# Gated decay linear attention layer with head norm and feed-forward product

A Trainium2 kernel in raw Bass, and a series of changes to it. Each change is traced through the code, then its result is given.

The kernel runs STEPS = 8 steps, each taking one 128-token block of two sequences and treating it as two chunks of 64 tokens. TensorE transposes and projects the normalised input, forms the chunk scores and the state updates, reads the decayed states, and multiplies by the gate, output and feed-forward weights. ScalarE applies the activations and copies PSUM to SBUF, VectorE masks scores, updates states and normalises heads, GPSIMD does elementwise work in SBUF, and the sync engine issues DMAs. Many SBUF operands have two slots chosen by n % 2, while the PSUM banks are reused for several purposes within one step. Hand-placed semaphores order the engines: producers increment counts, and consumers wait for thresholds, most of them computed from the step number.

## The inputs

The reference program's inputs, by name, type and shape:

~~~text
L0_attn_x: float32 [4, 512, 256]
L0_attn_log_decay: float32 [16]
L0_attn_Wq: float32 [256, 256]
L0_attn_Wk: float32 [256, 256]
L0_attn_Wv: float32 [256, 256]
L0_attn_Wo: float32 [256, 256]
L0_attn_Wg1: float32 [256, 16]
L0_attn_Wg2: float32 [16, 256]
L0_attn_norm_w: float32 [256]
L0_ffn_input2: float32 [256, 256]
L0_ffn_scale: float32 []
L0_ffn_scale1: float32 []
~~~

## The kernel

This version passes the check below. Parts that the changes do not touch are left out, as marked.

~~~python
from contextlib import ExitStack
import concourse.bass as bass
from concourse import mybir
F32 = mybir.dt.float32
F32R = mybir.dt.float32r
BF16 = mybir.dt.bfloat16
I32 = mybir.dt.int32
ALU = mybir.AluOpType
ACT = mybir.ActivationFunctionType
AX_X = mybir.AxisListType.X
P = 128
EPS = 1e-5
def layer_kernel(nc, x, log_decay, Wq, Wk, Wv, Wo, Wg1, Wg2, norm_w, W2, scale, scale1, out):
    B, N, D = x.shape
    H = log_decay.shape[0]
    E = D // H
    NB = N // P
    KH = D // P
    HH = H // KH
    C = P // 2
    GR = Wg1.shape[1]
    S = 2
    T = S * P
    W = KH * T
    PAIRS = B // S
    STEPS = PAIRS * NB
    RS_STEPS = 13
# ... lines 28 to 31 left out
    with ExitStack() as ctx:
        def sb(name, shape, dt=F32):
            return ctx.enter_context(nc.sbuf_tensor(name, shape, dt))
        def sem(name):
            return ctx.enter_context(nc.semaphore(name))
# ... lines 37 to 123 left out
        b_s = ctx.enter_context(nc.psum_tensor("b_s", [P, 1024], F32))
        b_o = ctx.enter_context(nc.psum_tensor("b_o", [P, 1024], F32))
        b_x = ctx.enter_context(nc.psum_tensor("b_x", [P, 512], F32))
        b_q = ctx.enter_context(nc.psum_tensor("b_q", [P, 512], F32))
        b_k = ctx.enter_context(nc.psum_tensor("b_k", [P, 512], F32))
        b_v = ctx.enter_context(nc.psum_tensor("b_v", [P, 512], F32))
# ... lines 130 to 223 left out
        def need(eng, s, v):
            if v > 0:
                eng.wait_ge(s, v)
        def known(n):
            return 0 <= n < STEPS
        def pair(n):
            return n % PAIRS
        def pos(n):
            return n // PAIRS
        def x_tiles(n):
            first = S * NB * pair(n) + pos(n)
            return slice(first, first + NB + 1, NB)
        def mids(n):
            return n + 1
        def ends(n):
            return min(n + 1, STEPS - PAIRS)
# ... lines 240 to 243 left out
        def _(sp):
            def load_w(n, w):
                sp.dma_start(w_f32[:, n], w.rearrange("(k p) n -> p k n", p=P)).then_inc(s_w[n], 16)
# ... lines 247 to 258 left out
            for p in range(PAIRS):
                for s in range(S):
                    b = S * p + s
                    sp.dma_start(x_sb[:, b * NB + 1:b * NB + NB, :], x_v[:, b * NB + 1:b * NB + NB, :]).then_inc(s_x[2 + p], 16)
            sp.dma_start(wo_f32[:], Wo.rearrange("(k p) n -> p k n", p=P)).then_inc(s_wo, 16)
            for kk in range(KH):
# ... lines 265 to 269 left out
            for s in range(S):
                sp.wait_ge(s_lasty, s + 1)
                sp.dma_start(out_v[:, last.start + NB * s, :], y[:, (STEPS - 1) % 2, s]).then_inc(s_laststored, 16)
            sp.wait_ge(s_stored[0], 16 * (STEPS // 2))
            sp.wait_ge(s_stored[1], 16 * (STEPS // 2 - 1))
            sp.wait_ge(s_laststored, 16 * S)
        @block.gpsimd
        def _(pool):
            g = nc.gpsimd
            def norm_factors(n):
                u = n % 2
                pool.wait_ge(s_mv, n + 1)
                g.tensor_tensor(var_eps[:], mean_var[:, u, :, 1], eps_col[:], ALU.add).then_inc(s_ve, 1)
                g.tensor_tensor(neg_mean[:], mean_var[:, u, :, 0], minus_one[:], ALU.mult).then_inc(s_ve, 1)
                pool.wait_ge(s_ve, 3 * n + 1)
                need(pool, s_xn, n - 1)
                g.tensor_tensor(rstd[:, u], var_eps[:], minus_half[:], ALU.pow).then_inc(s_ve, 1)
                pool.wait_ge(s_ve, 3 * n + 3)
                g.tensor_tensor(shift[:, u], neg_mean[:], rstd[:, u], ALU.mult).then_inc(s_shift, 1)
            def round_y(n):
                pool.wait_ge(s_e4, n + 1)
                g.tensor_tensor(e4_sum[:], e4_y[:, n % 2], e4_magic[:], ALU.add).then_inc(s_e4sum, 1)
                pool.wait_ge(s_e4sum, n + 1)
                need(pool, s_xqT, n)
                g.tensor_tensor(e4_q[:], e4_sum[:], e4_magic[:], ALU.subtract).then_inc(s_e4q, 1)
            def decay_q(n):
                pool.wait_ge(s_q, n + 1)
                need(pool, s_ops, n - 1)
                g.tensor_tensor(qd[:, n % 2].rearrange("p k (s t) -> p k s t", s=S), q_silu[:].rearrange("p k (s t) -> p k s t", s=S),
                                q_decay[:].unsqueeze(2).broadcast_to([P, KH, S, P]), ALU.mult).then_inc(s_qd, 1)
            def decay_k(n):
                pool.wait_ge(s_k, n + 1)
                need(pool, s_u, n - 1)
                g.tensor_tensor(kd[:, n % 2].rearrange("p s (h e) -> p s h e", h=H), k_nat[:].rearrange("p s (h e) -> p s h e", h=H),
                                k_decay[:].unsqueeze(1).unsqueeze(3).broadcast_to([P, S, H, E]), ALU.mult).then_inc(s_kd, 1)
            def keep_own(dst, src):
                return g.tensor_tensor(dst.rearrange("p k s (b e) -> p (k s) b e", b=2), src.rearrange("p k s (b e) -> p (k s) b e", b=2),
                                       head_parity[:].unsqueeze(1).unsqueeze(3).broadcast_to([P, KH * S, 2, E]), ALU.mult)
            def own_state_mid(n):
                pool.wait_ge(s_mid, mids(n))
                need(pool, s_ops, n - 1)
                keep_own(own_mid[:, n % 2], state_mid[:, pair(n)]).then_inc(s_ownmid, 1)
            def own_state_end(n):
                if pos(n) == NB - 1:
                    return
                pool.wait_ge(s_end, ends(n))
                need(pool, s_ops, n - PAIRS + 1)
                keep_own(own_end[:, pos(n) % 2, pair(n)], state_end[:, pair(n)]).then_inc(s_ownend, 1)
            def add_x(n):
                pool.wait_ge(s_sg, n + 1)
                need(pool, s_stored[n % 2], 16 * (n // 2))
                g.tensor_tensor(y[:, n % 2], sg[:].rearrange("p (s d) -> p s d", s=S), x_sb[:, x_tiles(n), :], ALU.add).then_inc(s_y, 1)
            g.iota(pos_row[:], pattern=[[0, 2], [1, C]], base=1, channel_multiplier=0, allow_small_or_imprecise_dtypes=True).then_inc(s_pool, 1)
            g.iota(lag[:], pattern=[[1, C]], base=0, channel_multiplier=-1, allow_small_or_imprecise_dtypes=True).then_inc(s_pool, 1)
            g.iota(pos_col64[:], pattern=[[0, 1]], base=2 * C - 1, channel_multiplier=-1, allow_small_or_imprecise_dtypes=True).then_inc(s_pool, 1)
            g.memset(minus_half[:], -0.5)
            g.memset(minus_one[:], -1.0)
# ... lines 327 to 339 left out
            g.affine_select(out=own_head[:], in_=ones_row[:], compare_op=ALU.is_ge, fill=0.0, base=0,
                            pattern=[[-E, HH]], channel_multiplier=1).then_inc(s_pool, 1)
            pool.wait_ge(s_pool, 10)
            g.affine_select(out=own_head[:], in_=own_head[:], compare_op=ALU.is_ge, fill=0.0, base=E - 1,
                            pattern=[[E, HH]], channel_multiplier=-1).then_inc(s_pool, 1)
            norm_factors(0)
            g.memset(wg1_a[:].bitcast(F32), 0.0).then_inc(s_pool, 1)
            g.memset(wg1_b[:].bitcast(F32), 0.0).then_inc(s_pool, 1)
            g.memset(head_sum[:], 0.0).then_inc(s_pool, 1)
            g.memset(wg2_stack[:].bitcast(F32), 0.0).then_inc(s_pool, 1)
            g.memset(v_par[:, 0], 0.0).then_inc(s_pool, 1)
            norm_factors(1)
            pool.wait_ge(s_shift, 2)
# ... lines 353 to 361 left out
            decay_q(0)
            g.memset(v_par[:, 1], 0.0).then_inc(s_pool, 1)
            pool.wait_ge(s_w2q, 3)
            g.tensor_tensor(w2_m[:], w2_y[:], w2_f32[:], ALU.add).then_inc(s_w2sum, 1)
# ... lines 366 to 385 left out
        def _(act):
            a = nc.scalar
            def normalise(n):
                u = n % 2
                act.wait_ge(s_shift, n + 1)
                need(act, s_xTps, n - 1)
                tiles = x_tiles(n)
                a.activation(xn[:, u, 0], x_sb[:, tiles.start, :], ACT.Identity, bias=shift[:, u, 0:1], scale=rstd[:, u, 0:1])
                a.activation(xn[:, u, 1], x_sb[:, tiles.start + NB, :], ACT.Identity, bias=shift[:, u, 1:2],
                             scale=rstd[:, u, 1:2]).then_inc(s_xn, 1)
            def high_xT(n):
                act.wait_ge(s_xTps, n + 1)
                need(act, s_vps, n - 1)
                a.activation(xT_hi[:, n % 2], ps_xT, ACT.Copy).then_inc(s_xThi, 1)
            def scale_y(n):
                act.wait_ge(s_xTlo, n + 1)
                need(act, s_e4sum, n - 1)
                a.activation(e4_y[:, n % 2].rearrange("p (k t) -> p k t", k=KH), ps_xT, ACT.Copy, scale=scales[:, 0:1]).then_inc(s_y4, 1)
            def silu_q(n):
                act.wait_ge(s_qps, n + 1)
                need(act, s_qd, n)
                a.activation(q_silu[:], ps_q, ACT.Silu).then_inc(s_q, 1)
            def silu_q_parity(n):
                need(act, s_score, n - 1)
                for par in range(2):
                    a.activation(q_par[:, n % 2, par], ps_q, ACT.Silu, scale=head_parity[:, par:par + 1]).then_inc(s_qpar, 1)
            def find_over(n):
                act.wait_ge(s_e4q, n + 1)
                act.wait_ge(s_probs, 4 * max(n, 1))
                need(act, s_ffn, n - 1)
                need(act, s_xqT, n)
                a.activation(ps_over, e4_q[:], ACT.Copy, scale=E4_OVER).then_inc(s_over, 1)
            def silu_k(n):
                act.wait_ge(s_kps, n + 1)
                need(act, s_kTps, n)
                need(act, s_kd, n)
                a.activation(k_nat[:], ps_k, ACT.Silu).then_inc(s_k, 1)
            def silu_v(n):
                act.wait_ge(s_vps, n + 1)
                need(act, s_ops, n - 1)
                dst = v_par[:, n % 2].rearrange("p (q c) -> p q c", q=2)[:, :, 0:W].rearrange("p q (a b e) -> p q a b e", a=H, b=2)[:, :, :, 0, :]
                src = b_v[:].rearrange("p (a b e) -> p b a e", a=H, b=2)
                a.activation(dst, src, ACT.Silu).then_inc(s_v, 1)
            def high_g1(n):
                act.wait_ge(s_g1ps, n + 1)
                need(act, s_gateps, n)
                a.activation(g1T[:], ps_g1T, ACT.Copy).then_inc(s_g1hi, 1)
            def gate(n):
                act.wait_ge(s_gateps, n + 1)
                need(act, s_og, n - 1)
                dst = gate_tanh[:, n % 2].rearrange("p c (z t) -> p z c t", z=KH * S)
                src = ps_gate.rearrange("p k (s c t) -> p (k s) c t", s=S, c=2)
                a.activation(dst, src, ACT.Tanh, scale=0.5).then_inc(s_gate, 1)
            def silu_ffn(n):
                act.wait_ge(s_ffnps, n + 1)
                need(act, s_sg, n - 2)
                a.activation(ffn_silu[:, n % 3], ps_score[0], ACT.Silu, scale=descale[:, 0:1]).then_inc(s_ffn, 1)
            def copy_kT(n):
                act.wait_ge(s_kTps, n + 1)
                need(act, s_score, n - 1)
                a.activation(kT[:, n % 2], ps_kT, ACT.Copy).then_inc(s_kT, 1)
            def square_o(n):
                act.wait_ge(s_og, n + 1)
                need(act, s_sum, n)
                a.activation(og_sq[:], og[:], ACT.Square).then_inc(s_sq, 1)
            def high_w(n):
                act.wait_ge(s_w[n], 16)
                a.activation(w_hi[:, n], w_f32[:, n], ACT.Copy).then_inc(s_whi, 1)
            act.wait_ge(s_pool, 4)
            a.activation(table_load[:, 0:1], eps_col[:, 0:1], ACT.Exp)
            high_w(0)
            high_w(1)
            high_w(2)
            normalise(0)
            act.wait_ge(s_dvec, 1)
# ... lines 461 to 522 left out
        def _(dve):
            v = nc.vector
            def stats(n):
                dve.wait_ge(s_x[n] if n < PAIRS else s_x[2 + pair(n)], 16 if n < PAIRS else 32)
                tiles = x_tiles(n)
                for s in range(S):
                    v.bn_stats(bn6[:, s], x_sb[:, tiles.start + NB * s, :]).then_inc(s_bn, 1)
                need(dve, s_shift, n - 1)
                for s in range(S):
                    dve.wait_ge(s_bn, S * n + s + 1)
                    mv = v.bn_aggr(mean_var[:, n % 2, s], bn6[:, s])
                mv.then_inc(s_mv, 1)
            def low_xT(n):
                dve.wait_ge(s_xThi, n + 1)
                need(dve, s_vps, n - 1)
                v.tensor_tensor(xT_lo[:, n % 2], ps_xT, xT_hi[:, n % 2].bitcast(F32), ALU.subtract).then_inc(s_xTlo, 1)
            def exponent(n):
                dve.wait_ge(s_y4, n + 1)
                v.tensor_scalar(e4_exp[:].bitcast(I32), e4_y[:, n % 2].bitcast(I32), 0x7F800000, None, ALU.bitwise_and).then_inc(s_exp, 1)
            def magic(n):
                dve.wait_ge(s_exp, n + 1)
                need(dve, s_e4q, n)
                v.tensor_scalar(e4_magic[:], e4_exp[:], E4_MIN, E4_MAGIC, ALU.max, ALU.mult).then_inc(s_e4, 1)
            def put_nan(n):
                dve.wait_ge(s_over, n + 1)
                need(dve, s_ffnps, n - 1)
                v.scalar_tensor_tensor(out=xqT[:, n % 2].rearrange("p k t -> p (k t)"), in0=ps_over, scalar=0.0, in1=e4_q[:],
                                       op0=ALU.mult, op1=ALU.add).then_inc(s_xqT, 1)
            def low_g1(n):
                dve.wait_ge(s_g1hi, n + 1)
                v.tensor_tensor(g1T[32:64], ps_g1T[32:64], g1T[32:64].bitcast(F32), ALU.subtract).then_inc(s_g1lo, 1)
            def mask(n, r):
                dve.wait_ge(s_score, n + 1)
                need(dve, s_ops, n)
                v.tensor_tensor(probs[:, r], ps_score[r].rearrange("p (s z) -> p s z", s=S),
                                decay_mask[:, r].unsqueeze(1).broadcast_to([P, S, 4 * C]), ALU.mult).then_inc(s_probs, 1)
            def add_state_mid(n):
                p = pair(n)
                dve.wait_ge(s_u, n + 1)
                need(dve, s_ownmid, n - PAIRS + 1)
                if pos(n) == 0:
                    v.tensor_copy(state_mid[:, p], ps_u[:, 0]).then_inc(s_mid, 1)
                else:
                    dve.wait_ge(s_end, ends(n - PAIRS))
                    for half in range(KH):
                        st = v.scalar_tensor_tensor(out=state_mid[:, p, half], in0=state_end[:, p, half], scalar=chunk_decay[:, half:half + 1],
                                                    in1=ps_u[:, 0, half], op0=ALU.mult, op1=ALU.add)
                    st.then_inc(s_mid, 1)
            def add_state_end(n):
                if pos(n) == NB - 1:
                    return
                p = pair(n)
                dve.wait_ge(s_mid, mids(n))
                need(dve, s_ownend, n - PAIRS + 1)
                for half in range(KH):
                    st = v.scalar_tensor_tensor(out=state_end[:, p, half], in0=state_mid[:, p, half], scalar=chunk_decay[:, half:half + 1],
                                                in1=ps_u[:, 1, half], op0=ALU.mult, op1=ALU.add)
                st.then_inc(s_end, 1)
            def gate_o(n):
                dve.wait_ge(s_ops, n + 1)
                dve.wait_ge(s_gate, n + 1)
                need(dve, s_sq, n)
                need(dve, s_on, n)
                v.scalar_tensor_tensor(out=og[:], in0=gate_tanh[:, n % 2], scalar=1.0, in1=ps_o,
                                       op0=ALU.add, op1=ALU.mult).then_inc(s_og, 1)
            def rsqrt(n):
                dve.wait_ge(s_sum, n + 1)
                v.tensor_scalar(rs_var, ps_sum, 2.0 / E, 4.0 * EPS, ALU.mult, ALU.add).then_inc(s_rs, 1)
                dve.wait_ge(s_rs, RS_STEPS * n + 1)
                v.tensor_scalar(og_rs[:].bitcast(I32), rs_var.bitcast(I32), -0.5, float(0x5F3759DF), ALU.mult, ALU.add).then_inc(s_rs, 1)
                for m in range(3):
                    dve.wait_ge(s_rs, RS_STEPS * n + 3 * m + 2)
                    v.scalar_tensor_tensor(out=rs_half, in0=og_rs[:], scalar=-0.5, in1=rs_var, op0=ALU.mult, op1=ALU.mult).then_inc(s_rs, 1)
                    dve.wait_ge(s_rs, RS_STEPS * n + 3 * m + 3)
                    v.tensor_tensor(rs_err, rs_half, og_rs[:], ALU.mult).then_inc(s_rs, 1)
                    dve.wait_ge(s_rs, RS_STEPS * n + 3 * m + 4)
                    v.scalar_tensor_tensor(out=og_rs[:] if m < 2 else rs_full, in0=rs_err, scalar=1.5, in1=og_rs[:],
                                           op0=ALU.add, op1=ALU.mult).then_inc(s_rs, 1)
                dve.wait_ge(s_rs, RS_STEPS * n + 11)
                v.tensor_copy(rs_hi[:], rs_full).then_inc(s_rs, 1)
                dve.wait_ge(s_rs, RS_STEPS * n + 12)
                v.scalar_tensor_tensor(out=rs_pair, in0=rs_hi[:].bitcast(F32), scalar=head_parity[:, 1:2], in1=rs_full,
                                       op0=ALU.mult, op1=ALU.subtract).then_inc(s_rs, 1)
                dve.wait_ge(s_rs, RS_STEPS * n + 13)
                need(dve, s_rsps, n)
                v.tensor_tensor(rs_spread[:], rs_pair.unsqueeze(1).broadcast_to([P, 4, C]),
                                own_block[:].unsqueeze(2).broadcast_to([P, 4, C]), ALU.mult).then_inc(s_spread, 1)
            def head_norm(n):
                dve.wait_ge(s_rsps, n + 1)
                dve.wait_ge(s_og, n + 1)
                need(dve, s_outps, S * n)
                v.tensor_tensor(on[:].rearrange("p k (s c t) -> p (k s) c t", s=S, c=2), og[:].rearrange("p c (z t) -> p z c t", z=KH * S),
                                ps_rs.rearrange("p k (s c t) -> p (k s) c t", s=S, c=2), ALU.mult).then_inc(s_on, 1)
            def product_last(s):
                n = STEPS - 1
                dve.wait_ge(s_outps, n * S + s + 1)
                dve.wait_ge(s_ffn, n + 1)
                dve.wait_ge(s_y, n)
                cols = slice(s * D, s * D + D)
                v.tensor_tensor(sg[:, cols], ps_last[s], ffn_silu[:, n % 3, cols], ALU.mult).then_inc(s_lastsg, 1)
            def add_x_last(s):
                n = STEPS - 1
                dve.wait_ge(s_lastsg, s + 1)
                dve.wait_ge(s_stored[n % 2], 16 * (n // 2))
                v.tensor_tensor(y[:, n % 2, s], sg[:, s * D:s * D + D], x_sb[:, x_tiles(n).start + NB * s, :], ALU.add).then_inc(s_lasty, 1)
            def product(n):
                dve.wait_ge(s_outps, S * (n + 1))
                dve.wait_ge(s_ffn, n + 1)
                need(dve, s_y, n)
                v.tensor_tensor(sg[:], b_q[:], ffn_silu[:, n % 3], ALU.mult).then_inc(s_sg, 1)
            def low_w(n):
                dve.wait_ge(s_whi, n + 1)
                v.tensor_tensor(w_lo[:, n], w_f32[:, n], w_hi[:, n].bitcast(F32), ALU.subtract).then_inc(s_wlo, 1)
# ... lines 636 to 639 left out
            for half in range(KH):
                v.tensor_tensor(ld_own[:, half], own_head[:], ld_row[:, half * HH:half * HH + HH], ALU.mult).then_inc(s_ldown, 1)
            dve.wait_ge(s_ldown, KH)
            v.tensor_reduce(ld_col[:], ld_own[:], AX_X, ALU.add)
# ... lines 644 to 686 left out
            for r in (0, 1, 3):
                rows = slice(32 * r, 32 * r + GR)
                v.tensor_copy(wg2_stack[rows], wg2_f32[rows]).then_inc(s_g2w, 1)
            dve.wait_ge(s_g2w, 1)
            v.tensor_tensor(wg2_stack[low_rows], wg2_f32[low_rows], wg2_hi[low_rows].bitcast(F32), ALU.subtract).then_inc(s_g2w, 1)
# ... lines 692 to 748 left out
        def _(pe):
            t = nc.tensor
            def transpose_x(n):
                pe.wait_ge(s_xn, n + 1)
                if n == 1:
                    pe.wait_ge(s_y4, 1)
                need(pe, s_on, n - 2)
                if n == 2:
                    pe.wait_ge(s_y4, 2)
                for s in range(S):
                    for kk in range(KH):
                        mm = t.transpose(ps_xT[:, kk, s * P:s * P + P], xn[:, n % 2, s, kk * P:kk * P + P], ident[:])
                mm.then_inc(s_xTps, 1)
            def project_q(n):
                u = n % 2
                pe.wait_ge(s_xThi, n + 1)
                need(pe, s_sg, n - 2)
                need(pe, s_q, n)
                for part in (w_hi, w_lo):
                    for half in range(KH):
                        for kk in range(KH):
                            t.matmul(ps_q[:, half], part[:, 0, kk, half * P:half * P + P], xT_hi[:, u, kk],
                                     start=(part is w_hi and half == 0 and kk == 0), stop=False, skip_group_check=True)
                pe.wait_ge(s_xTlo, n + 1)
                for half in range(KH):
                    for kk in range(KH):
                        mm = t.matmul(ps_q[:, half], w_hi[:, 0, kk, half * P:half * P + P], xT_lo[:, u, kk],
                                      start=False, stop=(kk == KH - 1), skip_group_check=True)
                mm.then_inc(s_qps, 1)
            def project_nat(n, s, dst, w):
                u = n % 2
                tok = slice(s * P, s * P + P)
                for kk in range(KH):
                    t.matmul(dst[:, s], xT_hi[:, u, kk, tok], w_hi[:, w, kk], start=(s == 0 and kk == 0), stop=False, skip_group_check=True)
                    t.matmul(dst[:, s], xT_hi[:, u, kk, tok], w_lo[:, w, kk], start=False, stop=False, skip_group_check=True)
                for kk in range(KH):
                    mm = t.matmul(dst[:, s], xT_lo[:, u, kk, tok], w_hi[:, w, kk], start=False, stop=(kk == KH - 1), skip_group_check=True)
                return mm
            def project_k(n, s):
                if s == 0:
                    need(pe, s_kT, n)
                mm = project_nat(n, s, ps_k, 1)
                if s == S - 1:
                    mm.then_inc(s_kps, 1)
            def project_v(n, s):
                if s == 0 and n > 0:
                    pe.wait_ge(s_g1lo, n + 1)
                mm = project_nat(n, s, ps_v, 2)
                if s == S - 1:
                    mm.then_inc(s_vps, 1)
            def project_g1(n):
                u = n % 2
                pe.wait_ge(s_v, max(n, 1))
                if n == 2:
                    pe.wait_ge(s_dvec, 8)
                for kk in range(KH):
                    t.matmul(ps_g1T, wg1_a[:, kk], xT_hi[:, u, kk], start=(kk == 0), stop=False)
                for kk in range(KH):
                    mm = t.matmul(ps_g1T, wg1_b[:, kk], xT_lo[:, u, kk], start=False, stop=(kk == KH - 1))
                mm.then_inc(s_g1ps, 1)
            def gate(n):
                pe.wait_ge(s_g1lo, n + 1)
                pe.wait_ge(s_probs, 4 * max(n, 1))
                need(pe, s_gate, n)
                for half in range(KH):
                    mm = t.matmul(ps_gate[:, half], wg2_stack[:, half * P:half * P + P], g1T[:], start=(half == 0), stop=True, skip_group_check=True)
                mm.then_inc(s_gateps, 1)
            def ffn(n):
                pe.wait_ge(s_xqT, max(n + 1, 2))
                pe.wait_ge(s_probs, 4 * max(n, 1))
                need(pe, s_ffn, n)
                for s in range(S):
                    for kk in range(KH):
                        mm = t.matmul(ps_ffn[:, s], xqT[:, n % 2, kk, s * P:s * P + P], w2_fp8[:, kk],
                                      start=(s == 0 and kk == 0), stop=(kk == KH - 1), skip_group_check=True)
                mm.then_inc(s_ffnps, 1)
            def transpose_k(n):
                pe.wait_ge(s_k, n + 1)
                for s in range(S):
                    for kk in range(KH):
                        mm = t.transpose(ps_kT[:, kk, s * P:s * P + P], k_nat[:, s, kk * P:kk * P + P], ident[:])
                mm.then_inc(s_kTps, 1)
            def scores(n):
                u = n % 2
                pe.wait_ge(s_kT, n + 1)
                pe.wait_ge(s_qpar, 2 * (n + 1))
                if n > 0:
                    pe.wait_ge(s_ffn, n + 1)
                    pe.wait_ge(s_gate, n + 1)
                    pe.wait_ge(s_og, n)
                for s in range(S):
                    for half in range(KH):
                        for c in range(2):
                            for r in range(4):
                                rows = slice(32 * r, 32 * r + 32)
                                tok = slice(s * P + c * C, s * P + c * C + C)
                                cols = slice((s * KH + half) * 2 * C, (s * KH + half + 1) * 2 * C)
                                mm = t.matmul(ps_score[r][c * C:c * C + C, cols], kT[rows, u, half, tok],
                                              q_par[rows, u, :, half, tok], start=True, stop=True, skip_group_check=True)
                mm.then_inc(s_score, 1)
            def state_steps(n):
                u = n % 2
                pe.wait_ge(s_kd, n + 1)
                pe.wait_ge(s_v, n + 1)
                pe.wait_ge(s_probs, 4 * n + 2)
                for half in range(KH):
                    for s in range(S):
                        for r in range(4):
                            for c in range(2 if pos(n) < NB - 1 else 1):
                                rows = slice(c * C, c * C + C)
                                heads = v_par[rows, u].rearrange("p (q z) -> p q z", q=2)[:, :, 0:W].rearrange("p q (a z) -> p a q z", a=H)
                                mm = t.matmul(ps_u[32 * r:32 * r + 32, c, half, s], kd[rows, u, s, half * P + 32 * r:half * P + 32 * r + 32],
                                              heads[:, s * HH + half * 4 + r, :, 0:E], start=True, stop=True, skip_group_check=True)
                mm.then_inc(s_u, 1)
            def from_state(n, c):
                u = n % 2
                if c == 0 and pos(n) == 0:
                    return
                if c == 0:
                    pe.wait_ge(s_qd, n + 1)
                    pe.wait_ge(s_mid, mids(n))
                    pe.wait_ge(s_ownend, ends(n - PAIRS))
                else:
                    pe.wait_ge(s_qd, n + 1)
                    pe.wait_ge(s_ownmid, n + 1)
                    if pos(n) < NB - 1:
                        pe.wait_ge(s_end, ends(n))
                for half in range(KH):
                    for s in range(S):
                        for r in range(4):
                            rows = slice(32 * r, 32 * r + 32)
                            st = own_end[rows, (pos(n) - 1) % 2, pair(n), half, s] if c == 0 else own_mid[rows, u, half, s]
                            z = (half * S + s) * C
                            t.matmul(ps_o[rows, c, z:z + C], st, qd[rows, u, half, s * P + c * C:s * P + c * C + C],
                                     start=(half == 0 and s == 0), stop=False, skip_group_check=True)
            def from_chunk(n, half, s):
                u = n % 2
                if half == 0 and s == 0:
                    pe.wait_ge(s_probs, 4 * (n + 1))
                    pe.wait_ge(s_v, n + 1)
                for par in range(2):
                    for r in range(4):
                        for c in range(2):
                            rows = slice(c * C, c * C + C)
                            z = (half * S + s) * C
                            i = (half * 2 + par) * C
                            blk = par * W + (s * HH + half * 4 + r) * 2 * E
                            mm = t.matmul(ps_o[32 * r:32 * r + 32, c, z:z + C], v_par[rows, u, blk:blk + 2 * E],
                                          probs[rows, r, s, i:i + C],
                                          start=(c == 0 and pos(n) == 0 and half == 0 and s == 0 and par == 0),
                                          stop=(par == 1), skip_group_check=True)
                if half == KH - 1 and s == S - 1:
                    mm.then_inc(s_ops, 1)
            def head_sums(n):
                pe.wait_ge(s_sq, n + 1)
                pe.wait_ge(s_y4, min(n + 3, STEPS))
                need(pe, s_on, n)
                for half in range(KH):
                    for s in range(S):
                        for c in range(2):
                            j = 2 * s + c
                            z = (half * S + s) * C
                            mm = t.matmul(ps_sum[32 * j:32 * j + 32], head_sum[:, half, 0:32], og_sq[:, c, z:z + C],
                                          start=(half == 0), stop=(half == KH - 1), skip_group_check=True)
                mm.then_inc(s_sum, 1)
            def spread_rs(n):
                pe.wait_ge(s_spread, n + 1)
                for half in range(KH):
                    mm = t.matmul(ps_rs[:, half], head_spread[:, half], rs_spread[:].rearrange("p j t -> p (j t)"),
                                  start=(half == 0), stop=True, skip_group_check=True)
                mm.then_inc(s_rsps, 1)
            def project_o(n):
                pe.wait_ge(s_on, n + 1)
                if known(n + 2):
                    pe.wait_ge(s_qpar, 2 * (n + 3))
                for s in range(S):
                    dst = ps_out[:, s] if n < STEPS - 1 else ps_last[s]
                    for kk in range(KH):
                        mm = t.matmul(dst, on[:, kk, s * P:s * P + P], wo_scaled[:, kk], start=(kk == 0 and (s == 0 or n == STEPS - 1)),
                                      stop=(kk == KH - 1), skip_group_check=True)
                    mm.then_inc(s_outps, 1)
            def keep_warm(count):
                for _ in range(count):
                    t.matmul(ps_score[1][:, 0:P], ident[:], ident[:], start=True, stop=True)
            pe.wait_ge(s_pool, 6)
            keep_warm(10)
            transpose_x(0)
            keep_warm(2)
            pe.wait_ge(s_wlo, 1)
            project_q(0)
            pe.wait_ge(s_wlo, 2)
            project_k(0, 0)
            project_k(0, 1)
            pe.wait_ge(s_wlo, 3)
            project_v(0, 0)
            project_v(0, 1)
            transpose_x(1)
            transpose_k(0)
            for n in range(0, STEPS + 1):
                nxt, cur, back = known(n + 1), known(n), known(n - 1)
                if cur:
                    scores(n)
                if nxt:
                    project_q(n + 1)
                if n == 0:
                    pe.wait_ge(s_g1w, 3)
                    project_g1(0)
                elif nxt:
                    project_g1(n + 1)
                if nxt:
                    project_k(n + 1, 0)
                    project_k(n + 1, 1)
                if cur:
                    state_steps(n)
                if n == 0:
                    pe.wait_ge(s_g2w, 5)
                    gate(0)
                    project_g1(1)
                if back:
                    if not cur:
                        keep_warm(8)
                    spread_rs(n - 1)
                if nxt:
                    project_v(n + 1, 0)
                    project_v(n + 1, 1)
                    gate(n + 1)
                if cur:
                    from_state(n, 0)
                    from_state(n, 1)
                if n == 0:
                    pe.wait_ge(s_w2q, 6)
                    ffn(0)
                if cur:
                    from_chunk(n, 0, 0)
                if known(n + 2):
                    transpose_x(n + 2)
                if cur:
                    from_chunk(n, 0, 1)
                if nxt:
                    transpose_k(n + 1)
                if n == 0:
                    pe.wait_ge(s_v, 2)
                    pe.wait_ge(s_hsum, 1)
                    for half in range(KH):
                        mm = t.transpose(ps_spread[:, half], head_sum[:, half], ident[:])
# ... lines 994 to 1008 left out
_INS = ['L0_attn_x', 'L0_attn_log_decay', 'L0_attn_Wq', 'L0_attn_Wk', 'L0_attn_Wv', 'L0_attn_Wo', 'L0_attn_Wg1',
        'L0_attn_Wg2', 'L0_attn_norm_w', 'L0_ffn_input2', 'L0_ffn_scale', 'L0_ffn_scale1']
_OUTS = [((4, 512, 256), 'float32')]
def kernel(**inputs):
# ... lines 1013 to 1018 left out
    for name in _INS:
# ... lines 1020 to 1023 left out
        args.append(nc.dram_tensor(f"in_{name}_dram", a.shape, _mybir.dt.from_np(a.dtype), kind="ExternalInput").ap())
    for i, (shape, dtype) in enumerate(_OUTS):
        dt = _mybir.dt.from_np(_np.dtype(dtype))
        args.append(nc.dram_tensor(f"out_{i}_dram", shape, dt, kind="ExternalOutput").ap())
# ... lines 1028 to 1031 left out
~~~

## The check

Each version is built for the chip and then run in the instruction-level simulator with its race detector on. The run must end, and the outputs must be finite and agree with the reference within bounds. A version can fail by a data race (a PSUM bank conflict among them), a semaphore race, a deadlock, NaN or inf, wrong values, a read of memory that it has not written, or a refusal by the build. The simulator fills memory that was never written with NaN and refuses most reads of bytes that still belong to an earlier tile.

## Change 1, to the kernel above

~~~diff
--- before.py
+++ after.py
@@ -828,38 +828,44 @@
                     for kk in range(KH):
                         mm = t.transpose(ps_kT[:, kk, s * P:s * P + P], k_nat[:, s, kk * P:kk * P + P], ident[:])
                 mm.then_inc(s_kTps, 1)
-            def scores(n):
+            def scores(n, first):
                 u = n % 2
-                pe.wait_ge(s_kT, n + 1)
-                pe.wait_ge(s_qpar, 2 * (n + 1))
-                if n > 0:
-                    pe.wait_ge(s_ffn, n + 1)
-                    pe.wait_ge(s_gate, n + 1)
-                    pe.wait_ge(s_og, n)
+                if first == 0:
+                    pe.wait_ge(s_kT, n + 1)
+                    pe.wait_ge(s_qpar, 2 * (n + 1))
+                    if n > 0:
+                        pe.wait_ge(s_ffn, n + 1)
+                        pe.wait_ge(s_gate, n + 1)
+                else:
+                    pe.wait_ge(s_probs, 4 * n + 2)
                 for s in range(S):
                     for half in range(KH):
                         for c in range(2):
-                            for r in range(4):
+                            for r in range(first, first + 2):
                                 rows = slice(32 * r, 32 * r + 32)
                                 tok = slice(s * P + c * C, s * P + c * C + C)
                                 cols = slice((s * KH + half) * 2 * C, (s * KH + half + 1) * 2 * C)
-                                mm = t.matmul(ps_score[r][c * C:c * C + C, cols], kT[rows, u, half, tok],
+                                mm = t.matmul(ps_score[r % 2][c * C:c * C + C, cols], kT[rows, u, half, tok],
                                               q_par[rows, u, :, half, tok], start=True, stop=True, skip_group_check=True)
-                mm.then_inc(s_score, 1)
-            def state_steps(n):
+                                if (s, half, c) == (S - 1, KH - 1, 1):
+                                    mm.then_inc(s_score, 1)
+            def state_steps(n, half):
                 u = n % 2
-                pe.wait_ge(s_kd, n + 1)
-                pe.wait_ge(s_v, n + 1)
-                pe.wait_ge(s_probs, 4 * n + 2)
-                for half in range(KH):
-                    for s in range(S):
-                        for r in range(4):
-                            for c in range(2 if pos(n) < NB - 1 else 1):
-                                rows = slice(c * C, c * C + C)
-                                heads = v_par[rows, u].rearrange("p (q z) -> p q z", q=2)[:, :, 0:W].rearrange("p q (a z) -> p a q z", a=H)
-                                mm = t.matmul(ps_u[32 * r:32 * r + 32, c, half, s], kd[rows, u, s, half * P + 32 * r:half * P + 32 * r + 32],
-                                              heads[:, s * HH + half * 4 + r, :, 0:E], start=True, stop=True, skip_group_check=True)
-                mm.then_inc(s_u, 1)
+                if half == 0:
+                    pe.wait_ge(s_kd, n + 1)
+                    pe.wait_ge(s_v, n + 1)
+                    need(pe, s_og, n)
+                    if n > 0:
+                        pe.wait_ge(s_rs, RS_STEPS * (n - 1) + 1)
+                for s in range(S):
+                    for r in range(4):
+                        for c in range(2):
+                            rows = slice(c * C, c * C + C)
+                            heads = v_par[rows, u].rearrange("p (q z) -> p q z", q=2)[:, :, 0:W].rearrange("p q (a z) -> p a q z", a=H)
+                            mm = t.matmul(ps_u[32 * r:32 * r + 32, c, half, s], kd[rows, u, s, half * P + 32 * r:half * P + 32 * r + 32],
+                                          heads[:, s * HH + half * 4 + r, :, 0:E], start=True, stop=True, skip_group_check=True)
+                if half == KH - 1:
+                    mm.then_inc(s_u, 1)
             def from_state(n, c):
                 u = n % 2
                 if c == 0 and pos(n) == 0:
@@ -901,8 +907,6 @@
                     mm.then_inc(s_ops, 1)
             def head_sums(n):
                 pe.wait_ge(s_sq, n + 1)
-                pe.wait_ge(s_y4, min(n + 3, STEPS))
-                need(pe, s_on, n)
                 for half in range(KH):
                     for s in range(S):
                         for c in range(2):
@@ -913,6 +917,8 @@
                 mm.then_inc(s_sum, 1)
             def spread_rs(n):
                 pe.wait_ge(s_spread, n + 1)
+                if known(n + 2):
+                    pe.wait_ge(s_xTlo, n + 3)
                 for half in range(KH):
                     mm = t.matmul(ps_rs[:, half], head_spread[:, half], rs_spread[:].rearrange("p j t -> p (j t)"),
                                   start=(half == 0), stop=True, skip_group_check=True)
@@ -942,39 +948,44 @@
             pe.wait_ge(s_wlo, 3)
             project_v(0, 0)
             project_v(0, 1)
+            transpose_k(0)
             transpose_x(1)
-            transpose_k(0)
             for n in range(0, STEPS + 1):
                 nxt, cur, back = known(n + 1), known(n), known(n - 1)
                 if cur:
-                    scores(n)
+                    scores(n, 0)
                 if nxt:
                     project_q(n + 1)
+                if cur:
+                    scores(n, 2)
                 if n == 0:
                     pe.wait_ge(s_g1w, 3)
                     project_g1(0)
-                elif nxt:
-                    project_g1(n + 1)
                 if nxt:
                     project_k(n + 1, 0)
+                if cur:
+                    state_steps(n, 0)
+                if nxt:
                     project_k(n + 1, 1)
                 if cur:
-                    state_steps(n)
+                    state_steps(n, 1)
                 if n == 0:
                     pe.wait_ge(s_g2w, 5)
                     gate(0)
-                    project_g1(1)
+                if nxt:
+                    project_g1(n + 1)
                 if back:
-                    if not cur:
-                        keep_warm(8)
                     spread_rs(n - 1)
                 if nxt:
                     project_v(n + 1, 0)
+                if cur:
+                    from_state(n, 0)
+                if nxt:
                     project_v(n + 1, 1)
+                if cur:
+                    from_state(n, 1)
+                if nxt:
                     gate(n + 1)
-                if cur:
-                    from_state(n, 0)
-                    from_state(n, 1)
                 if n == 0:
                     pe.wait_ge(s_w2q, 6)
                     ffn(0)
~~~

The change splits `scores` and `state_steps` into two calls each, folds the score output into `ps_score[r % 2]`, moves or drops several waits, and reorders the TensorE stream. Two things are to be checked: whether each `mask(n, r)` reads the bank that `scores` filled for that `r`, and whether every wait on `s_score` matches the four increments a step now makes.

`scores(n, first)` writes `ps_score[r % 2]`, so r = 2 and 3 land in blocks 0 and 1, while `mask(n, r)` still reads `ps_score[r]`. A block is S * KH * 2 * C = 512 FP32 columns, one bank. `b_s` holds two of the four; the removed `pe.wait_ge(s_og, n)`, counted by `gate_o` after it reads `ps_o`, ties the other two to `b_o`.

In step 0 `mask(0, 2)` waits only for `s_score` at 1, the r = 0 tail of `scores(0, 0)`, and `need(dve, s_ops, n)` is void. `state_steps(0, 0)` stands behind `scores(0, 2)`, which needs two masks, and `from_chunk(0, 0, 0)` needs four. `mask(0, 2)` reads `b_o` before any matmul has written it.

The counts are a second fault: with four increments a step, n + 1 lets `mask(0, 1)` start before r = 1's tail ends. `ffn` and `gate`, which reuse `b_s`, wait for four masks where the old `state_steps` waited for two, so the `b_o` masks come first and the empty read is met first.

Verdict: it reads memory that it has not written, or goes out of bounds.

Result: the version read memory that it had not written, or went out of bounds.

~~~text
RuntimeError: Attempt to read data for psum tensor b_o (id: 2) accessed memory that's uninitialized
~~~

## Change 2, to the kernel above

This one passes the check and is taken as given; some later changes start from it.

~~~diff
--- before.py
+++ after.py
@@ -552,7 +552,7 @@
                 dve.wait_ge(s_g1hi, n + 1)
                 v.tensor_tensor(g1T[32:64], ps_g1T[32:64], g1T[32:64].bitcast(F32), ALU.subtract).then_inc(s_g1lo, 1)
             def mask(n, r):
-                dve.wait_ge(s_score, n + 1)
+                dve.wait_ge(s_score, 2 * n + (1 if r > 1 else 2))
                 need(dve, s_ops, n)
                 v.tensor_tensor(probs[:, r], ps_score[r].rearrange("p (s z) -> p s z", s=S),
                                 decay_mask[:, r].unsqueeze(1).broadcast_to([P, S, 4 * C]), ALU.mult).then_inc(s_probs, 1)
@@ -833,19 +833,21 @@
                 pe.wait_ge(s_kT, n + 1)
                 pe.wait_ge(s_qpar, 2 * (n + 1))
                 if n > 0:
-                    pe.wait_ge(s_ffn, n + 1)
-                    pe.wait_ge(s_gate, n + 1)
                     pe.wait_ge(s_og, n)
-                for s in range(S):
-                    for half in range(KH):
-                        for c in range(2):
-                            for r in range(4):
-                                rows = slice(32 * r, 32 * r + 32)
-                                tok = slice(s * P + c * C, s * P + c * C + C)
-                                cols = slice((s * KH + half) * 2 * C, (s * KH + half + 1) * 2 * C)
-                                mm = t.matmul(ps_score[r][c * C:c * C + C, cols], kT[rows, u, half, tok],
-                                              q_par[rows, u, :, half, tok], start=True, stop=True, skip_group_check=True)
-                mm.then_inc(s_score, 1)
+                for group in ((2, 3), (0, 1)):
+                    if n > 0 and group == (0, 1):
+                        pe.wait_ge(s_ffn, n + 1)
+                        pe.wait_ge(s_gate, n + 1)
+                    for s in range(S):
+                        for half in range(KH):
+                            for c in range(2):
+                                for r in group:
+                                    rows = slice(32 * r, 32 * r + 32)
+                                    tok = slice(s * P + c * C, s * P + c * C + C)
+                                    cols = slice((s * KH + half) * 2 * C, (s * KH + half + 1) * 2 * C)
+                                    mm = t.matmul(ps_score[r][c * C:c * C + C, cols], kT[rows, u, half, tok],
+                                                  q_par[rows, u, :, half, tok], start=True, stop=True, skip_group_check=True)
+                    mm.then_inc(s_score, 1)
             def state_steps(n):
                 u = n % 2
                 pe.wait_ge(s_kd, n + 1)
~~~

## Change 3, on top of change 2

~~~diff
--- before.py
+++ after.py
@@ -552,7 +552,7 @@
                 dve.wait_ge(s_g1hi, n + 1)
                 v.tensor_tensor(g1T[32:64], ps_g1T[32:64], g1T[32:64].bitcast(F32), ALU.subtract).then_inc(s_g1lo, 1)
             def mask(n, r):
-                dve.wait_ge(s_score, 2 * n + (1 if r > 1 else 2))
+                dve.wait_ge(s_score, n + 1)
                 need(dve, s_ops, n)
                 v.tensor_tensor(probs[:, r], ps_score[r].rearrange("p (s z) -> p s z", s=S),
                                 decay_mask[:, r].unsqueeze(1).broadcast_to([P, S, 4 * C]), ALU.mult).then_inc(s_probs, 1)
~~~

The change makes `mask(n, r)` wait for `s_score` to reach `n + 1` for every `r`, while `scores` still increments it twice per step. Two things are to be checked: whether a count of `n + 1` means that the group filling `ps_score[r]` in step `n` has finished, and whether another wait ahead of `mask(n, r)` on VectorE orders it after that group.

`scores` issues group (2, 3), increments `s_score`, issues group (0, 1) and increments again, so step n takes the count from 2n to 2n + 2. In step 0 the count 1 that every `mask(0, r)` waits for is the end of group (2, 3). The 16 matmuls of group (0, 1) follow, with the `s_ffn` and `s_gate` waits skipped at n = 0, and write `ps_score[0]` and `ps_score[1]` in `b_s`. `mask(0, 0)` reads the whole of `ps_score[0]`, and its wait is met before they have finished. In step 1 the threshold 2 was already reached in step 0.

The other wait in `mask` is `need(dve, s_ops, n)`. At n = 0 it emits nothing, and for n >= 1 it counts the last `from_chunk(n - 1)` matmul, issued ahead of `scores(n)`. Neither wait covers group (0, 1).

VectorE can therefore read a `b_s` bank on partitions 0 to 127 while TensorE writes partitions 0 to 63 of it. The Trainium skill's PSUM page says that two engines in one bank and quadrant are not arbitrated and collide.

Verdict: it fails with a data race.

Result: the version failed with a data race.

~~~text
PsumBankConflict: PSUM bank conflict (core 0): DVE READ(b_s) and the earlier PE WRITE(b_s) both use PSUM bank 0, partitions 0-31, and nothing orders them: the earlier instruction is PE instruction #89 and engine DVE is only synchronized with PE instructions through #76. Two engines may not access one 2048-byte PSUM bank within the same 32-partition quadrant at the same time, reads included and whether or not their bytes overlap (here partitions 0-63 on PE and 0-127 on DVE): the bank is one single-ported RAM per partition and the hardware does not arbitrate. On trn2 the NEFF runs to completion and NRT reports TRAINIUM_NC_ERROR_TYPE_PSUM_COLLISION (NRT_EXEC_COMPLETED_WITH_ERR, code 1004), a colliding read can return corrupted data and a colliding Activation or DVE write is mostly dropped; measured for every pairing of a PE write, an Activation read or write and a DVE read or write in one block, clean across quadrants and across banks. Order the two with a semaphore wait, or put them on different banks. (neuron-cc's scheduler fences such pairs, in a pass concourse does not run; Tile serializes the accesses to each PSUM bank.)
[cut]
~~~

## Change 4, on top of change 2

~~~diff
--- before.py
+++ after.py
@@ -406,7 +406,7 @@
                 need(act, s_qd, n)
                 a.activation(q_silu[:], ps_q, ACT.Silu).then_inc(s_q, 1)
             def silu_q_parity(n):
-                need(act, s_score, n - 1)
+                need(act, s_score, 2 * (n - 1))
                 for par in range(2):
                     a.activation(q_par[:, n % 2, par], ps_q, ACT.Silu, scale=head_parity[:, par:par + 1]).then_inc(s_qpar, 1)
             def find_over(n):
@@ -442,7 +442,7 @@
                 a.activation(ffn_silu[:, n % 3], ps_score[0], ACT.Silu, scale=descale[:, 0:1]).then_inc(s_ffn, 1)
             def copy_kT(n):
                 act.wait_ge(s_kTps, n + 1)
-                need(act, s_score, n - 1)
+                need(act, s_score, 2 * (n - 1))
                 a.activation(kT[:, n % 2], ps_kT, ACT.Copy).then_inc(s_kT, 1)
             def square_o(n):
                 act.wait_ge(s_og, n + 1)
~~~

The change raises the `s_score` threshold in `silu_q_parity` and `copy_kT` from `n - 1` to `2 * (n - 1)`. Two things are to be checked: whether that count means both groups of `scores(n - 2)` have finished reading the `q_par` and `kT` slots about to be rewritten, and whether TensorE can reach it without first needing the `s_qpar` or `s_kT` increments that these functions make.

`scores(n)` adds two to `s_score`, one at the end of each group, so the count after `scores(n - 2)` is 2 * (n - 1). Matmuls on TensorE complete in program order, so that count means all 32 matmuls of that step have read their operands. `scores(n - 2)` is the last reader of slot n % 2 of `q_par` and `kT` before step n refills it: for n = 4 the wait is for 6, the second increment of `scores(2)`. For n = 0 and 1 the threshold is not positive, `need` emits no wait, and the slot is used for the first time.

To bring the count to 6, `scores(2)` waits for `s_kT` at 3 and `s_qpar` at 6. Calls 0 to 2 of `copy_kT` and `silu_q_parity` supply both, so call 4 is not needed.

The new wait also delays nothing. `copy_kT(4)` first waits for `transpose_k(4)`, and `silu_q_parity(4)` reads the `ps_q` that `project_q(4)` fills. TensorE issues both behind `scores(3)`, when the count has reached 8.

Verdict: it passes the check.

Result: the version passed the check.

## Change 5, on top of change 4

~~~diff
--- before.py
+++ after.py
@@ -406,7 +406,7 @@
                 need(act, s_qd, n)
                 a.activation(q_silu[:], ps_q, ACT.Silu).then_inc(s_q, 1)
             def silu_q_parity(n):
-                need(act, s_score, 2 * (n - 1))
+                need(act, s_score, n - 1)
                 for par in range(2):
                     a.activation(q_par[:, n % 2, par], ps_q, ACT.Silu, scale=head_parity[:, par:par + 1]).then_inc(s_qpar, 1)
             def find_over(n):
~~~

The change lowers the `s_score` threshold in `silu_q_parity` from `2 * (n - 1)` to `n - 1` and leaves `copy_kT` as it was. Two things are to be checked: whether both groups of `scores(n - 2)` have finished reading `q_par[:, n % 2]` before `silu_q_parity(n)` writes it, and whether the `s_qps` wait in `silu_q(n)` precedes that write and follows those reads.

`silu_q_parity(4)` writes `q_par[:, 0]`, last read by `scores(2)`, whose two groups bring `s_score` to 5 and 6. The wait is now for 3, the first group of `scores(1)`, so this count by itself does not cover those reads. `copy_kT(4)` keeps its wait for 6, and `kT` is unaffected.

The parity activations take `ps_q` as their input, and `project_q(4)` fills it. `silu_q(4)` holds `act.wait_ge(s_qps, n + 1)`, that is 5; `silu_q_parity` carries no `s_qps` wait, and the version it starts from reads `ps_q` without a race, so that count is already met ahead of it on ScalarE's FIFO queue. The diff leaves this alone.

The fifth `s_qps` increment is on the last matmul of `project_q(4)`, issued in iteration 3 behind `scores(3)` and so behind `scores(2)`. The Trainium skill's page "TensorE: Matmul & The Clock Gate" states that matmuls start and end in program order, so both groups of `scores(2)` have read the slot first. The same order holds for every n from 2 to 7.

Verdict: it passes the check.

Result: the version passed the check.
